# A change to a kernel

A Trainium2 kernel in raw Bass. Each change is traced through the code before it is run; then its result is given, and at the end why.

## The inputs

From the reference program:

~~~python
kernel_name = 'mk_hybrid_d1_jaxref_r8_850f54'
~~~

The reference program's inputs, by name, type and shape:

~~~text
L0_attn_a_x: float32 [2, 1024, 128]
L0_attn_a_norm_w: float32 [128]
L0_attn_a_in_w: float32 [512, 128]
L0_attn_a_in_b: float32 [512]
L0_attn_a_dwa_k: float32 [256, 1, 4]
L0_attn_a_dwa_b: float32 [256]
L0_attn_a_A: float32 [256, 16]
L0_attn_a_Bm: float32 [16, 256]
L0_attn_a_sym_k: float32 [256, 1, 9]
L0_attn_a_sym_b: float32 [256]
L0_attn_a_pw_w: float32 [256, 256]
L0_attn_a_pw_b: float32 [256]
L0_attn_a_ha_w: float32 [128, 256]
L0_attn_a_ha_b: float32 [128]
L0_attn_a_hb_w: float32 [128, 256]
L0_attn_a_hb_b: float32 [128]
L0_attn_a_fuse_w: float32 [256, 256]
L0_attn_a_fuse_b: float32 [256]
L0_attn_a_out_w: float32 [128, 256]
L0_attn_a_out_b: float32 [128]
L0_attn_b_qkv_w: float32 [384, 128]
L0_attn_b_qkv_b: float32 [384]
L0_attn_b_out_w: float32 [128, 128]
L0_attn_b_out_b: float32 [128]
L0_ffn_fast_b: float32 [16, 16]
L0_ffn_w_fc: float32 [512, 128]
L0_ffn_w_proj: float32 [128, 512]
L0_ffn_u: float32 [512, 16]
L0_ffn_v: float32 [16, 128]
L0_ffn_gate: float32 []
~~~

## The kernel

This version passes the check below. Parts that the changes do not touch are left out, as marked.

~~~python
from contextlib import ExitStack
import concourse.bass as bass
from concourse import mybir
F32 = mybir.dt.float32
BF16 = mybir.dt.bfloat16
ALU = mybir.AluOpType
ACT = mybir.ActivationFunctionType
AX = mybir.AxisListType
P = 128
B, L, D = 2, 1024, 128
NT = B * L // P
BT = L // P
CH = 512
NCH = B * L // CH
TC = CH // P
DI = 2 * D
KC = DI // P
DS = 16
DC = 4
KS = 9
PAD = 4
LP = L + 2 * PAD
HID = 512
KH = HID // P
RANK = 16
H, HD = 16, 8
QH = 4
GQ = H // QH
NQ = B * GQ
PARTS = 3
QK_ROWS = PARTS * PARTS * HD
SHIFT_ROW = QK_ROWS
ROWS = 96
NBUF = 3
VW = 32
EPS_LN, EPS_RMS = 1e-5, 1e-6
SCALE = float(HD) ** -0.5
STEPS = 2 * BT
NR = 3
NPB = 4
ORDER = "emememevm"
EBANKS = (0, 1, 3)
E_MORE = 24
MBANKS = (4, 5, 6, 7)
COPY_O_AFTER = 0
MS = ORDER.count("m")
HT = QH * TC
NU = 2 * HT
LEAD = 16
MQ = 2 * (NU + 2)
M0 = NU + LEAD
ROW_MAX_AT = 1
TURN_MAX_AT = 3
TURN_O_AT = 2
O_NUMBER = (TURN_O_AT * MS, (BT + TURN_O_AT) * MS + 2)
O_NUMBER_LAST = (TURN_O_AT * MS, NU - LEAD + 2)
O_LAST = M0 + (NQ - 1) * MQ + NU - LEAD + 3
STORED = 16 * 2 * PARTS
NEGATED = [NU + TURN_MAX_AT]
for n in range(NQ):
    for half in range(2):
        units = (half + 1) * NU - LEAD + TURN_MAX_AT * (n < NQ - 1)
        outputs = sum(units > at * MS for at in (TURN_O_AT, BT + TURN_O_AT))
        NEGATED.append(M0 + n * MQ + units + outputs + half)
PROJECT_AT = (11, 12)
SHIFT = 16 * PARTS
assert MQ % len(MBANKS) == 0 and M0 % len(MBANKS) == 0 and MS * BT == NU and LEAD % MS == 0
assert STEPS % NPB == 0 and QH * STEPS % len(EBANKS) == 1
IN_B, SYM_B, DWA_B, PW_B, HA_B, HB_B, FU_B, NORM, BQ, BK = 0, 4, 6, 8, 10, 11, 12, 14, 15, 16
NVEC = 17
TURN_MIX, TURN_F1, TURN_QKV, TURN_F2 = (NCH * i for i in range(4))
TOK_MIX, TOK_F1, TOK_V, TOK_AO, TOK_F2 = [0, 1, 2, 3], [4, 5, 7, 9], [6, 8, 10, 11], [12, 13, 14, 15], [16, 17, 18, 19]
VAR0 = (0, 1, 1 + NCH, 1 + 2 * NCH)
WIDE_IN = 0
IN_ORDER = [(0, 2), (0, 3), (1, 2), (1, 3), (0, 0), (0, 1), (1, 0), (1, 1)]
WIDE_Y = WIDE_IN + 4 * NCH
WIDE_F1 = WIDE_Y + KC * NCH
WIDE_QK = WIDE_F1 + KH * NCH
WIDE_F2 = WIDE_QK + 2 * NCH
def exp_bank(n0, e, last):
    if not last or e < E_MORE:
        return EBANKS[(n0 + e) % 3], 3
    ring = [EBANKS[(n0 + E_MORE + i) % 3] for i in range(3)] + [4, 5]
    return ring[(e - E_MORE) % 5], 3 if e < E_MORE + 5 else 5
def build(nc, ins, out):
    x_d, norm_w, in_w, in_b, dwa_k, dwa_b, A_d, Bm_d, sym_k, sym_b, pw_w, pw_b, ha_w, ha_b, hb_w, hb_b, \
        fuse_w, fuse_b, out_w, out_b, qkv_w, qkv_b, ao_w, ao_b, fb_d, wfc_d, wproj_d, u_d, v_d, gate_d = ins
    ctx = ExitStack()
    with ctx:
        def sb(name, shape, dt=F32):
            return ctx.enter_context(nc.sbuf_tensor(name, shape, dt))
        def sem(name):
            return ctx.enter_context(nc.semaphore(name))
# ... lines 94 to 114 left out
        aob_bc = sb("aob_bc", [P, D])
        ident = sb("ident", [P, P])
        vcol = sb("vcol", [P, NVEC])
        in_T = sb("in_T", [P, 4, D])
# ... lines 119 to 156 left out
        v_tok = us[:, :, :].rearrange("p b l -> p (b l)")[:, 0:NT * H * HD].rearrange("p (i d) -> p i d", i=NT)
        qt = [sb(f"qt{r}", [ROWS, 2, QH, CH], BF16)[:, :, :, :] for r in range(NBUF - 1)]
        kt = [sb(f"kt{r}", [ROWS, 2, QH, CH], BF16)[:, :, :, :] for r in range(NBUF - 1)]
        for i, buf in enumerate((qt, kt)):
            buf.append(val_h[0:ROWS, i * QH * L:(i + 1) * QH * L].rearrange("p (h j t) -> p h j t", h=2, j=QH))
        v4 = [sb(f"v4_{r}", [P, BT, QH, VW]) for r in range(NBUF)]
        ones_rows = xr[:, :, :].rearrange("p i d -> p (i d)").bitcast(BF16)[0:PARTS, :]
        pexp = [gate[:, 0, :, :], gate[:, 1, :, :], acc[:, 0, :, :], acc[:, 1, :, :]]
        pexp = [b.rearrange("p k l -> p (k l)").rearrange("p (j c) -> p j c", j=QH) for b in pexp]
        o_sb = sb("o_sb", [P, CH])
        o_rc = sb("o_rc", [P, TC, QH])
        attn = sb("attn", [P, NQ, HD, QH * BT])
        relu = gate_f[:, 0:NR * CH].rearrange("p (i c) -> p i c", i=NR)
        qk_r = gate_f[:, NR * CH:(NR + 2) * CH].rearrange("p (w c) -> p w c", w=2)
        attn_f = attn[:, :, :, :].rearrange("p n d w -> p (n d w)")
        qk_s = [attn_f[:, 0:PARTS * CH], gate_f[:, (NR + 2) * CH:(NR + 2 + PARTS) * CH]]
        qk_s = [b.bitcast(BF16).rearrange("p (w i c) -> p w i c", w=2, i=PARTS) for b in qk_s]
        u_rows = h[:, :, :].rearrange("p i d -> p (i d)").rearrange("p (b l) -> p b l", b=B)
        tap_bufs = [attn_f[:, i * CH:(i + 1) * CH] for i in range(4)]
        mx = sb("mx", [P, 2, HT, 2])
        mx_row = sb("mx_row", [P, HT])
        nm = sb("nm", [HT, P])
        nr = sb("nr", [HT, P])
        nm_s = sb("nm_s", [HT, PARTS, P], BF16)
        ps = [ctx.enter_context(nc.psum_tensor(f"ps{i}", [P, CH], F32)) for i in range(8)]
        def bank(i):
            return ps[i][:, :]
        def tap_buf(j):
            return tap_bufs[(j - 1) % 4]
        q_scr = nc.dram_tensor("q_scr", [PARTS, GQ * HD, NCH, QH, CH], BF16, kind="Internal").ap()
        k_scr = nc.dram_tensor("k_scr", [PARTS, GQ * HD, NCH, QH, CH], BF16, kind="Internal").ap()
        s_x = [sem(f"s_x{c}") for c in range(NCH)]
        s_w_in, s_w_taps, s_w_mix, s_vec = sem("s_w_in"), sem("s_w_taps"), sem("s_w_mix"), sem("s_vec")
        s_w_tern, s_w_ffn, s_w_att = sem("s_w_tern"), sem("s_w_ffn"), sem("s_w_att")
        ident_zero, ident_ready, pads_ready = sem("ident_zero"), sem("ident_ready"), sem("pads_ready")
        consts_ready, v4_zero, v4_ones = sem("consts_ready"), sem("v4_zero"), sem("v4_ones")
        dve_step, rc_ready, shift_step, xr_step = sem("dve_step"), sem("rc_ready"), sem("shift_step"), sem("xr_step")
        setup_mm, setup_ev, tern_ready, ua_ready = sem("setup_mm"), sem("setup_ev"), sem("tern_ready"), sem("ua_ready")
        us_in = [sem(f"us_in{b}") for b in range(B)]
        var_ready, std_ready, xn_ready = sem("var_ready"), sem("std_ready"), sem("xn_ready")
        xr_coef, xr_ready = sem("xr_coef"), sem("xr_ready")
        turn_mm, turned = sem("turn_mm"), sem("turned")
        wide_mm, wide_read = sem("wide_mm"), sem("wide_read")
        tok_mm, tok_read = sem("tok_mm"), sem("tok_read")
        u_mm, u_read, conv_done, silu_done = sem("u_mm"), sem("u_read"), sem("conv_done"), sem("silu_done")
        tap_ready, tap_added = sem("tap_ready"), sem("tap_added")
        sq_ready = sem("sq_ready")
        part0_ready, part1_ready, split_ready = sem("part0_ready"), sem("part1_ready"), sem("split_ready")
        scr_done = [sem(f"scr_done{i}") for i in range(2)]
        qk_in = [sem(f"qk_in{r}") for r in range(NBUF)]
        shift_in, v4_ready = sem("shift_in"), sem("v4_ready")
        exp_mm, exp_done, pv_mm = sem("exp_mm"), sem("exp_done"), sem("pv_mm")
        o_copied = sem("o_copied")
        m_mm, m_read, rows_ready, max_step = sem("m_mm"), sem("m_read"), sem("rows_ready"), sem("max_step")
        shift_split = sem("shift_split")
        attn_flat = sem("attn_flat")
        ao_biased, stored = sem("ao_biased"), sem("stored")
        x_src = x_d.rearrange("b (i p) d -> p (b i) d", p=P)
        out_dst = out.rearrange("b (i p) d -> p (b i) d", p=P)
        vectors = [(at, v.rearrange("(m p) -> m p", p=P)) for at, v in (
            (IN_B, in_b), (SYM_B, sym_b), (DWA_B, dwa_b), (PW_B, pw_b), (HA_B, ha_b), (HB_B, hb_b), (FU_B, fuse_b),
            (NORM, norm_w))]
        q_k_biases = [(at, qkv_b.rearrange("(a h w d) -> w a h d", a=1, w=3, d=HD)[w]) for at, w in ((BQ, 0), (BK, 1))]
        block = ctx.enter_context(nc.Block())
        @block.sync
        def _(sp):
            for c in range(NCH):
                sp.dma_start(x[:, TC * c:TC * c + TC, :], x_src[:, TC * c:TC * c + TC, :]).then_inc(s_x[c], 16)
            for at, v in vectors[5:]:
                sp.dma_start(vec_n[at:at + v.shape[0], :], v).then_inc(s_vec, 16)
            for at, v in q_k_biases:
                sp.dma_start(vec_n[at:at + 1, :].rearrange("a (h d) -> a h d", d=HD), v).then_inc(s_vec, 16)
            for dst, src in ((ksym[:, :, :], sym_k.rearrange("(k p) o t -> p k (o t)", p=P)),
                             (a_n[:, :, :], A_d.rearrange("(k p) s -> p k s", p=P)),
# ... lines 231 to 243 left out
            for b in range(B):
                sp.wait_ge(u_read, 2 * (b + 1))
                for t in range(DC):
                    at = PAD + 1 - t
                    sp.dma_start(us[32 * t:32 * t + 32, b, at:at + L],
                                 u_rows[32 * t:32 * t + 32, b, :]).then_inc(us_in[b], 16)
            def store_parts(c):
                for w, scr in ((0, q_scr), (1, k_scr)):
                    sp.wait_ge(split_ready, 2 * c + w + 1)
                    for i in range(PARTS):
                        sp.dma_start(scr[i, :, c, :, :].rearrange("x j t -> j x t"),
                                     qk_s[c % 2][:, w, i, :]).then_inc(scr_done[c % 2], 16)
            def load_quad(n):
                b, g = divmod(n, GQ)
                rows = slice(g * HD, (g + 1) * HD)
                for i in range(PARTS):
                    at = i * PARTS * HD
                    src = q_scr[i, rows, 2 * b:2 * b + 2, :, :].rearrange("d h j t -> d (h j t)")
                    dst = qt[n % NBUF][at:at + PARTS * HD, :, :, :].rearrange("x h j t -> x (h j t)")
                    sp.dma_start(dst, src.unsqueeze(0).broadcast_to([PARTS, HD, QH * L])).then_inc(qk_in[n % NBUF], 16)
                    src = k_scr[:, rows, 2 * b:2 * b + 2, :, :].rearrange("i d h j t -> i d (h j t)")
                    dst = kt[n % NBUF][at:at + PARTS * HD, :, :, :].rearrange("x h j t -> x (h j t)")
                    sp.dma_start(dst, src).then_inc(qk_in[n % NBUF], 16)
            def load_shift(hn):
                sp.wait_ge(shift_split, hn + 1)
                n, half = divmod(hn, 2)
                for i in range(PARTS):
                    dst = qt[n % NBUF][SHIFT_ROW + i:SHIFT_ROW + i + 1, half, :, :]
                    sp.dma_start(dst.rearrange("a j (k p) -> a (j k) p", p=P),
                                 nm_s[:, i, :]).then_inc(shift_in, 16)
            sp.wait_ge(consts_ready, 2 * NBUF + 1)
            for r in range(NBUF):
                sp.dma_start(kt[r][SHIFT_ROW:SHIFT_ROW + PARTS, :, :, :].rearrange("i h j t -> i (h j t)"),
                             ones_rows).then_inc(qk_in[r], 16)
            store_parts(0)
# ... lines 279 to 287 left out
            for n in range(NQ):
                if 1 <= n and n + 2 < NQ:
                    sp.wait_ge(exp_mm, STEPS * QH * n)
                    if n + 2 == GQ:
                        for i in range(2):
# ... lines 293 to 297 left out
            for c in range(NCH):
                sp.wait_ge(tok_read, TOK_F2[c] + 1)
                sp.dma_start(out_dst[:, TC * c:TC * c + TC, :], x[:, TC * c:TC * c + TC, :]).then_inc(stored, 16)
            sp.wait_ge(stored, 16 * NCH)
        @block.gpsimd
        def _(pool):
            pool.memset(ident[:, :], 0.0).then_inc(ident_zero, 1)
            pool.wait_ge(ident_zero, 1)
            pool.affine_select(out=ident[:, :], in_=ident[:, :], compare_op=ALU.not_equal, fill=1.0, base=0,
# ... lines 307 to 339 left out
            for r in range(NBUF):
                pool.memset(qt[r][64:ROWS, :, :, :].bitcast(F32), 0.0).then_inc(consts_ready, 1)
                pool.memset(kt[r][64:ROWS, :, :, :].bitcast(F32), 0.0).then_inc(consts_ready, 1)
            pool.wait_ge(consts_ready, 2 * NBUF)
            pool.memset(ones_rows, 1.0).then_inc(consts_ready, 1)
# ... lines 345 to 348 left out
            for c in range(NCH):
                tiles = slice(TC * c, TC * (c + 1))
                pool.wait_ge(xn_ready, NCH * 2 + c + 1)
                pool.tensor_tensor(x[:, tiles, :], x[:, tiles, :],
                                   aob_bc[:, :].unsqueeze(1).broadcast_to([P, TC, D]), ALU.add).then_inc(ao_biased, 1)
                for w in range(2):
                    pool.wait_ge(part1_ready, 2 * c + w + 1)
# ... lines 356 to 359 left out
            def quad_v(n):
                b, g = divmod(n, GQ)
                if n >= NBUF:
                    pool.wait_ge(pv_mm, STEPS * (n - NBUF + 1))
                src = v_tok[:, b * BT:(b + 1) * BT, :].rearrange("p c (j g d) -> p g c j d", g=GQ, d=HD)
                pool.tensor_copy(v4[n % NBUF][:, :, :, 0:HD], src[:, g, :, :, :]).then_inc(v4_ready, 1)
            def split_shift(hn):
                pool.wait_ge(m_read, NEGATED[hn] + 1)
                if hn:
                    pool.wait_ge(shift_in, hn * SHIFT)
                pool.tensor_copy(nm_s[:, 0, :], nm[:, :]).then_inc(shift_step, 1)
                pool.wait_ge(shift_step, hn * 3 + 1)
                pool.tensor_tensor(nr[:, :], nm[:, :], nm_s[:, 0, :], ALU.subtract).then_inc(shift_step, 1)
                pool.wait_ge(shift_step, hn * 3 + 2)
                pool.tensor_copy(nm_s[:, 1, :], nr[:, :]).then_inc(shift_step, 1)
                pool.wait_ge(shift_step, hn * 3 + 3)
                pool.tensor_tensor(nm_s[:, 2, :], nr[:, :], nm_s[:, 1, :], ALU.subtract).then_inc(shift_split, 1)
            for n in range(NBUF):
# ... lines 378 to 386 left out
        def _(act):
            act.dma_start(in_n[:, :, :], in_w.rearrange("(m p) d -> p m d", p=P)).then_inc(s_w_in, 16)
            for at, v in vectors[:5]:
                act.dma_start(vec_n[at:at + v.shape[0], :], v).then_inc(s_vec, 16)
            def root(f, lo, hi, k=0):
                act.activation(small[:, f, k + 1, lo:hi], small[:, f, k, lo:hi], ACT.Sqrt).then_inc(std_ready, 1)
            def turn_copy(i):
                c = i % NCH
                act.wait_ge(turn_mm, i + 1)
                act.activation(hT[:, c * CH:(c + 1) * CH], bank(i % 2), ACT.Copy).then_inc(turned, 1)
            def ev(k, dst, src, func=ACT.Copy, **kw):
                act.wait_ge(setup_mm, k)
                act.activation(dst, src, func, **kw).then_inc(setup_ev, 1)
            def flat(w):
                return w[:, :, :].rearrange("p m o -> p (m o)")
# ... lines 402 to 419 left out
            def causal_out(b):
                for q in range(2):
                    act.wait_ge(u_mm, 2 * b + q + 1)
                    act.activation(u_rows[:, b, q * CH:(q + 1) * CH], bank(6 + q), ACT.Copy).then_inc(u_read, 1)
            def tap(j):
                k, src = KC - 1, val[:, B - 1, KC - 1, j + CH:j + L]
                if j == 0:
                    act.activation(acc[:, B - 1, k, CH:L], src, ACT.Identity, scale=ksym[:, k, 0:1],
                                   bias=vcol[:, SYM_B + k:SYM_B + k + 1]).then_inc(tap_ready, 1)
                else:
                    if j > 4:
                        act.wait_ge(tap_added, j - 4)
                    act.activation(tap_buf(j), src, ACT.Identity, scale=ksym[:, k, j:j + 1]).then_inc(tap_ready, 1)
            def silu(b):
                for k in range(KC):
                    if (b, k) == (B - 1, KC - 1):
                        act.wait_ge(tap_added, KS - 1)
                        act.wait_ge(conv_done, 2 * KC * B - 1)
                    else:
                        act.wait_ge(conv_done, 2 * (KC * b + k + 1))
                    act.activation(acc[:, b, k, :], acc[:, b, k, :], ACT.Silu).then_inc(silu_done, 1)
# ... lines 441 to 479 left out
            def stds(f, c):
                act.wait_ge(var_ready, VAR0[f] + c + 1)
                root(f, TC * c, TC * (c + 1))
            def first_parts(c):
                for w in range(2):
                    i = WIDE_QK + 2 * c + w
                    act.wait_ge(wide_mm, i + 1)
                    if c >= 2:
                        act.wait_ge(scr_done[c % 2], STORED * (c // 2))
                    act.activation(qk_s[c % 2][:, w, 0, :], bank(2 + i % 4), ACT.Identity,
                                   bias=vcol[:, BQ + w:BQ + w + 1]).then_inc(part0_ready, 1)
            def second_parts(c):
                for w in range(2):
                    act.wait_ge(wide_read, WIDE_QK + 2 * c + w + 1)
                    act.activation(qk_s[c % 2][:, w, 1, :], qk_r[:, w, :], ACT.Copy).then_inc(part1_ready, 1)
            def rectify(c, wide0, sq0):
                for m in range(KH):
                    i, n = wide0 + KH * c + m, KH * c + m
                    act.wait_ge(wide_mm, i + 1)
                    if sq0 + n >= NR:
                        act.wait_ge(sq_ready, sq0 + n - NR + 1)
                    act.activation(relu[:, n % NR, :], bank(2 + i % 4), ACT.Relu).then_inc(wide_read, 1)
# ... lines 502 to 528 left out
            second_parts(3)
            def copy_o(hn, turned_at):
                act.wait_ge(pv_mm, hn * BT + BT)
                if turned_at is not None:
                    act.wait_ge(m_mm, turned_at)
                act.activation(o_sb[:, :], bank(2), ACT.Copy).then_inc(o_copied, 1)
            def quad(n0, trip, first, last):
                n = trip * NBUF + n0
                for s in range(STEPS):
                    if not (first and s < NPB):
                        act.wait_ge(pv_mm, n * STEPS + (s - NPB + 1))
                    for j in range(QH):
                        act.wait_ge(exp_mm, n * (STEPS * QH) + (s * QH + j + 1))
                        act.activation(pexp[s % NPB][:, j, :], bank(exp_bank(n0, s * QH + j, last)[0]), ACT.Exp,
                                       scale=SCALE).then_inc(exp_done, 1)
                        if s == 1 and j == COPY_O_AFTER and not first:
                            copy_o(n * 2 - 1, n * MQ + (M0 - MQ + O_NUMBER[1] + 1))
                        if s == BT + 1 and j == COPY_O_AFTER:
                            copy_o(n * 2, None if first else n * MQ + (M0 + O_NUMBER[0] + 1))
# ... lines 548 to 564 left out
        def _(dve):
            steps = [0]
            def settled(ins):
                steps[0] += 1
                ins.then_inc(dve_step, 1)
                dve.wait_ge(dve_step, steps[0])
# ... lines 571 to 583 left out
            def chunk_stats(f, c):
                stats(f, TC * c, TC * (c + 1))
            def norm(f, c):
                lo, hi = TC * c, TC * (c + 1)
                dve.wait_ge(std_ready, VAR0[f] + c + 1)
                settled(dve.reciprocal(small[:, f, 2, lo:hi], small[:, f, 1, lo:hi]))
                settled(dve.scalar_tensor_tensor(out=small[:, f, 3, lo:hi], in0=mv[:, f, lo:hi, 0], scalar=-1.0,
                                                 in1=small[:, f, 2, lo:hi], op0=ALU.mult, op1=ALU.mult))
                for i in range(lo, hi):
                    ins = dve.tensor_scalar(h[:, i, :], x[:, i, :], small[:, f, 2, i:i + 1],
                                            small[:, f, 3, i:i + 1], ALU.mult, ALU.add)
                    if i == hi - 1:
                        ins.then_inc(xn_ready, 1)
# ... lines 597 to 613 left out
            for c in range(NCH):
# ... lines 615 to 618 left out
                if c == 1:
                    dve.tensor_scalar(xr_c[:, :], small[:, 0, 4, :], 1.0, None, ALU.add).then_inc(xr_coef, 1)
                    dve.scalar_tensor_tensor(out=small[:, 0, 6, :], in0=mv[:, 0, :, 0], scalar=-1.0,
                                             in1=small[:, 0, 4, :], op0=ALU.mult, op1=ALU.mult).then_inc(xr_coef, 1)
# ... lines 623 to 631 left out
            dve.tensor_reduce(sc[:, 0, 0:KH], wfc, AX.X, ALU.add,
                              apply_absolute_value=True).then_inc(dve_step, 1)
            steps[0] += 1
            settled(dve.tensor_reduce(sc[:, 0, KH:KH + 1], wpr_n[:, :], AX.X, ALU.add, apply_absolute_value=True))
            dve.tensor_scalar(sc[:, 1, 0:KH], sc[:, 0, 0:KH], 1.0 / D, 1e-5, ALU.mult, ALU.max).then_inc(dve_step, 1)
            steps[0] += 1
            settled(dve.tensor_scalar(sc[:, 1, KH:KH + 1], sc[:, 0, KH:KH + 1], 1.0 / HID, 1e-5, ALU.mult, ALU.max))
            dve.tensor_scalar(sc[:, 2, :], sc[:, 1, :], 0.5, None, ALU.mult).then_inc(dve_step, 1)
            dve.tensor_scalar(sc[:, 3, :], sc[:, 1, :], -0.5, None, ALU.mult).then_inc(dve_step, 1)
            steps[0] += 2
            dve.wait_ge(dve_step, steps[0])
# ... lines 643 to 655 left out
            def conv(b, streams):
                tap = {}
                for j in range(KS):
                    for k, lo, w in streams:
                        src, dst = val[:, b, k, j + lo:j + lo + w], acc[:, b, k, lo:lo + w]
                        if j == 0:
                            ins = dve.tensor_scalar(dst, src, ksym[:, k, 0:1], vcol[:, SYM_B + k:SYM_B + k + 1],
                                                    ALU.mult, ALU.add)
                        else:
                            dve.wait_ge(dve_step, tap[k, lo])
                            ins = dve.scalar_tensor_tensor(out=dst, in0=src, scalar=ksym[:, k, j:j + 1], in1=dst,
                                                           op0=ALU.mult, op1=ALU.add)
                        if j < KS - 1:
                            steps[0] += 1
                            tap[k, lo] = steps[0]
                            ins.then_inc(dve_step, 1)
                        else:
                            ins.then_inc(conv_done, 2 * w // L)
            def gated(b):
                for q in range(2):
                    for m in range(KC):
                        i = WIDE_Y + (2 * b + q) * KC + m
                        dve.wait_ge(wide_mm, i + 1)
                        dve.scalar_tensor_tensor(out=gate[:, b, m, q * CH:(q + 1) * CH], in0=bank(2 + i % 4),
                                                 scalar=cb[:, m:m + 1], in1=gate[:, b, m, q * CH:(q + 1) * CH],
                                                 op0=ALU.add, op1=ALU.mult).then_inc(wide_read, 1)
            def mixed(c):
                dve.wait_ge(tok_mm, TOK_MIX[c] + 1)
                dve.wait_ge(xr_ready, TC * (c + 1))
                add_tokens(TOK_MIX, c, xr)
            def add_tokens(tok, c, base):
                tiles = slice(TC * c, TC * (c + 1))
                dve.tensor_tensor(x[:, tiles, :].rearrange("p i d -> p (i d)"), bank(6 + tok[c] % 2),
                                  base[:, tiles, :].rearrange("p i d -> p (i d)"), ALU.add).then_inc(tok_read, 1)
            dve.wait_ge(setup_ev, 1)
            dve.wait_ge(wide_read, WIDE_IN + 4)
# ... lines 692 to 698 left out
            def squares(c, wide0, tok):
                for m in range(KH):
                    i = wide0 + KH * c + m
                    dve.wait_ge(wide_read, i + 1)
                    if c >= 2 and m == 0:
                        dve.wait_ge(tok_mm, tok[c - 2] + 1)
                    r = relu[:, (KH * c + m) % NR, :]
                    dve.tensor_tensor(r2_buf[:, c % 2, m, :], r, r, ALU.mult).then_inc(sq_ready, 1)
            def take_tokens(tok, c):
                dve.wait_ge(tok_mm, tok[c] + 1)
                add_tokens(tok, c, x)
            def qkv_out(c):
                tiles = slice(TC * c, TC * (c + 1))
                for w in range(2):
                    i = WIDE_QK + 2 * c + w
                    dve.wait_ge(part0_ready, 2 * c + w + 1)
                    if c:
                        dve.wait_ge(split_ready, 2 * (c - 1) + w + 1)
                    dve.scalar_tensor_tensor(out=qk_r[:, w, :], in0=bank(2 + i % 4),
                                             scalar=vcol[:, BQ + w:BQ + w + 1], in1=qk_s[c % 2][:, w, 0, :],
                                             op0=ALU.add, op1=ALU.subtract).then_inc(wide_read, 1)
                dve.wait_ge(tok_mm, TOK_V[c] + 1)
                dve.tensor_tensor(v_tok[:, tiles, :], bank(6 + TOK_V[c] % 2).rearrange("p (i d) -> p i d", d=D),
                                  bv_bc[:, :].unsqueeze(1).broadcast_to([P, TC, D]), ALU.add).then_inc(tok_read, 1)
            def mix_stats(c):
                dve.wait_ge(tok_read, TOK_MIX[c] + 1)
                chunk_stats(1, c)
# ... lines 726 to 735 left out
            squares(0, WIDE_F1, TOK_F1)
            norm(1, 3)
            for c in range(NCH):
                if c + 1 < NCH:
                    squares(c + 1, WIDE_F1, TOK_F1)
                if c >= 2:
                    qkv_out(c - 2)
                take_tokens(TOK_F1, c)
                dve.wait_ge(tok_read, TOK_F1[c] + 1)
                chunk_stats(2, c)
                norm(2, c)
            qkv_out(2)
            qkv_out(3)
            def unit_max(half, u, i, k):
                dve.wait_ge(m_mm, i + 1)
                dve.tensor_reduce(mx[:, half, u // 2, u % 2:u % 2 + 1], bank(MBANKS[k % 4]), AX.X,
                                  ALU.max).then_inc(m_read, 1)
            def row_max(half, i):
                dve.wait_ge(m_read, i)
                dve.tensor_tensor(mx_row[:, :], mx[:, half, :, 0], mx[:, half, :, 1], ALU.max).then_inc(rows_ready, 1)
            def negate(hn, i, k):
                dve.wait_ge(m_mm, i + 1)
                if not isinstance(hn, int) or hn >= 1:
                    dve.wait_ge(shift_split, hn)
                dve.tensor_scalar(nm[:, :], bank(MBANKS[k % 4])[0:HT, 0:P], -1.0, None,
                                  ALU.mult).then_inc(m_read, 1)
            def norm_o(n, half, i, k):
                dve.wait_ge(m_read, i)
                dve.wait_ge(m_mm, i + 1)
                o = bank(MBANKS[k % 4]).rearrange("p (c j w) -> p c j w", c=TC, j=QH)
                dve.reciprocal(o_rc[:, :, :], o[:, :, :, HD]).then_inc(rc_ready, 1)
                dve.wait_ge(rc_ready, n * 2 + (half + 1))
                quad_out = attn[:, n, :, :] if isinstance(n, int) else attn[:, bass.ds(n, 1), :, :].rearrange(
                    "p a d w -> p (a d) w")
                dst = quad_out.rearrange("p d (j c) -> p c j d", j=QH)[:, TC * half:TC * (half + 1), :, :]
                dve.tensor_tensor(dst, o[:, :, :, 0:HD], o_rc[:, :, :].unsqueeze(3).broadcast_to([P, TC, QH, HD]),
                                  ALU.mult).then_inc(m_read, 1)
            def maxima(hn, half, u, i, k, exist):
                if u == ROW_MAX_AT:
                    row_max(1 - half, i - u if exist else i)
                if u == TURN_MAX_AT:
                    negate(hn - 1, i, k)
                    i, k = i + 1, k + 1
                if exist:
                    unit_max(half, u, i, k)
                    k = k + 1
                return k
            def flatten(c, quads):
                b, q = divmod(c, 2)
                dst = h[:, TC * c:TC * (c + 1), :].rearrange("p d (j g w) -> p g d j w", j=QH, g=GQ)
                for g in quads:
                    src = attn[:, GQ * b + g, TC * q:TC * (q + 1), :].rearrange("p d (j w) -> p d j w", j=QH)
                    dve.tensor_copy(dst[:, g, :, :, :], src).then_inc(attn_flat, 1)
            def projected(c):
                dve.wait_ge(ao_biased, c + 1)
                take_tokens(TOK_AO, c)
                dve.wait_ge(tok_read, TOK_AO[c] + 1)
                chunk_stats(3, c)
            def quad(n, first, last):
                base = n * MQ + M0
                k = 1 if first else 0
                for s in range(STEPS):
                    half = s // BT
                    if s % BT == TURN_O_AT and not (first and half == 0):
                        norm_o(n if half else n - 1, 1 - half, base + k, k)
                        k += 1
                        if last and half:
                            projected(0)
                            projected(1)
                    if last and s == BT:
                        dve.wait_ge(m_read, base + k)
                        for c, quads in ((0, range(GQ)), (1, range(GQ)), (2, range(GQ - 1)), (3, range(GQ - 1))):
                            flatten(c, quads)
                    for m in range(MS):
                        h, u = divmod(NU + LEAD + s * MS + m, NU)
                        if not (last and h > 2):
                            k = maxima(n * 2 + h, h % 2, u, base + k, k, not (last and h == 2))
            for u in range(NU):
                unit_max(0, u, u, u)
            k = NU
            for u in range(LEAD):
                k = maxima(1, 1, u, k, k, True)
            quad(0, True, False)
            with dve.Fori(0, 2) as i:
                for q in range(NBUF):
                    quad(i * NBUF + (1 + q), False, False)
            quad(NQ - 1, False, True)
            norm_o(NQ - 1, 1, O_LAST, O_LAST)
            dve.wait_ge(m_read, O_LAST + 1)
            flatten(2, [GQ - 1])
            flatten(3, [GQ - 1])
# ... lines 827 to 838 left out
        def _(pe):
            pe.wait_ge(ident_ready, 1)
            pe.wait_ge(s_vec, 16 * 10)
            pe.transpose(bank(0)[:, 0:NVEC], vec_n[:, :], ident[0:NVEC, 0:NVEC]).then_inc(setup_mm, 1)
            pe.wait_ge(s_w_in, 16)
            for m in range(4):
                mm = pe.transpose(bank(1)[:, m * P:(m + 1) * P], in_n[:, m, :], ident[:, :])
            mm.then_inc(setup_mm, 1)
            def turn(i, src):
                if i >= 2:
                    pe.wait_ge(turned, i - 1)
                for t in range(TC):
                    mm = pe.transpose(bank(i % 2)[:, t * P:(t + 1) * P], src(t), ident[:, :])
                mm.then_inc(turn_mm, 1)
            def turn_h(f, i):
                c = i % NCH
                pe.wait_ge(xn_ready, f * NCH + c + 1)
                turn(i, lambda t: h[:, TC * c + t, :])
            def wide(i, pairs):
                if i >= 4:
                    pe.wait_ge(wide_read, i - 3)
                for k, (w, a) in enumerate(pairs):
                    mm = pe.matmul(bank(2 + i % 4), w, a, start=(k == 0), stop=(k == len(pairs) - 1))
                mm.then_inc(wide_mm, 1)
            def tokens(i, pairs):
                if i >= 2:
                    pe.wait_ge(tok_read, i - 1)
                for t in range(TC):
                    group = pairs(t)
                    for k, (a, w) in enumerate(group):
                        mm = pe.matmul(bank(6 + i % 2)[:, t * P:(t + 1) * P], a, w,
                                       start=(k == 0), stop=(k == len(group) - 1))
                mm.then_inc(tok_mm, 1)
            def causal(b):
                for q in range(2):
                    if b:
                        pe.wait_ge(u_read, 2 * (b - 1) + q + 1)
                    for k in range(KC):
                        mm = pe.matmul(bank(6 + q), ua[:, k, :], val[:, b, k, PAD + q * CH:PAD + (q + 1) * CH],
                                       start=(k == 0), stop=(k == KC - 1))
                    mm.then_inc(u_mm, 1)
            def y_mm(b, q, blocks=range(KC)):
                pe.wait_ge(us_in[b], 16 * DC)
                for m in blocks:
                    cols = slice(q * CH, (q + 1) * CH)
                    wide(WIDE_Y + (2 * b + q) * KC + m,
                         [(wb_T[:, k, m * P:(m + 1) * P], acc[:, b, k, cols]) for k in range(KC)]
                         + [(g_T[:, m * P:(m + 1) * P], us[:, b, PAD + q * CH:PAD + (q + 1) * CH])])
# ... lines 887 to 914 left out
            for w in range(3):
                pe.transpose(bank(5)[:, w * P:(w + 1) * P], qkv_n[:, w, :], ident[:, :])
            pe.transpose(bank(5)[:, 3 * P:4 * P], ao_n[:, :], ident[:, :]).then_inc(setup_mm, 1)
            causal(1)
            pe.wait_ge(u_read, 2 * B)
# ... lines 920 to 934 left out
            pe.wait_ge(setup_ev, 7)
            pe.matmul(bank(1)[0:RANK, :], fb_n[:, :], u_T[:, :], start=True, stop=True).then_inc(setup_mm, 1)
            for k in range(KC):
                mm = pe.matmul(bank(4)[0:DS, 0:1], a_n[:, k, :], vcol[:, DWA_B + k:DWA_B + k + 1],
# ... lines 939 to 941 left out
            for k in range(KC):
                mm = pe.matmul(bank(2)[:, k * DI:(k + 1) * DI], xy[:, k * P:(k + 1) * P], fu_T[:, 1, :],
                               start=True, stop=True)
            mm.then_inc(setup_mm, 1)
            pe.wait_ge(setup_ev, 12)
            pe.matmul(bank(3)[:, 0:DI], y1rep[:, :], fu_T[:, 0, :], start=True, stop=True).then_inc(setup_mm, 1)
            pe.wait_ge(setup_ev, 14)
            pe.wait_ge(silu_done, KC)
            y_mm(0, 0, [0])
            pe.matmul(bank(6), v_n[:, :], z_s[:, :], start=True, stop=False)
            for m in range(KH):
                mm = pe.matmul(bank(6)[:, m * P:(m + 1) * P], tern_fc[:, m, :], ident[:, :], start=False,
                               stop=(m == KH - 1))
            mm.then_inc(setup_mm, 1)
            y_mm(0, 0, [1])
            for k in range(KC):
                mm = pe.matmul(bank(0)[:, k:k + 1], bm_n[:, k * P:(k + 1) * P], v1[:, :], start=True, stop=True)
            mm.then_inc(setup_mm, 1)
            for k in range(KC):
# ... lines 961 to 971 left out
            for o in range(KC):
                pe.matmul(bank(0)[:, o:o + 1], fu_T[:, 0, o * P:(o + 1) * P], v3[:, :], start=True, stop=False)
                mm = pe.matmul(bank(0)[:, o:o + 1], fu_T[:, 1, o * P:(o + 1) * P], w1[:, :], start=False, stop=True)
            mm.then_inc(setup_mm, 1)
            pe.wait_ge(setup_ev, 20)
# ... lines 977 to 988 left out
            def fc(c, turn0, wide0):
                pe.wait_ge(turned, turn0 + c + 1)
                for m in range(KH):
                    wide(wide0 + KH * c + m, [(fc_T[:, m * P:(m + 1) * P], hT[:, c * CH:(c + 1) * CH])])
            def proj(c, sq0, tok):
                pe.wait_ge(sq_ready, sq0 + KH * (c + 1))
                tokens(tok[c], lambda t: [(r2_buf[:, c % 2, m, t * P:(t + 1) * P], wp_T[:, m, :])
                                            for m in range(KH)])
            def qk(c):
                pe.wait_ge(turned, TURN_QKV + c + 1)
                for w in range(2):
                    wide(WIDE_QK + 2 * c + w, [(att_T[:, w, :], hT[:, c * CH:(c + 1) * CH])])
            def v(c):
                tokens(TOK_V[c], lambda t: [(hT[:, c * CH + t * P:c * CH + (t + 1) * P], att_T[:, 2, :])])
# ... lines 1003 to 1010 left out
            fc(3, TURN_F1, WIDE_F1)
            qk(0)
            v(0)
            turn_h(2, TURN_QKV + 1)
            proj(2, 0, TOK_F1)
            qk(1)
            v(1)
            proj(3, 0, TOK_F1)
            turn_h(2, TURN_QKV + 2)
            qk(2)
            v(2)
            turn_h(2, TURN_QKV + 3)
            qk(3)
            v(3)
            def m_free(i):
                if not isinstance(i, int) or i >= len(MBANKS):
                    pe.wait_ge(m_read, i - (len(MBANKS) - 1))
            def max_mm(r, half, u, i, k):
                (j, c), keys = divmod(u // 2, TC), u % 2
                m_free(i)
                pe.matmul(bank(MBANKS[k % 4]), qt[r][0:QK_ROWS, half, j, c * P:(c + 1) * P],
                          kt[r][0:QK_ROWS, keys, j, :], start=True, stop=True).then_inc(m_mm, 1)
            def turn_max(hn, i, k):
                pe.wait_ge(rows_ready, hn + 1)
                m_free(i)
                pe.transpose(bank(MBANKS[k % 4])[0:HT, 0:P], mx_row[:, :], ident[:, :]).then_inc(m_mm, 1)
            def turn_o(hn, i, k):
                pe.wait_ge(o_copied, hn + 1)
                m_free(i)
                for t in range(TC):
                    mm = pe.transpose(bank(MBANKS[k % 4])[:, t * P:(t + 1) * P], o_sb[:, t * P:(t + 1) * P],
                                      ident[:, :])
                mm.then_inc(m_mm, 1)
            def pv(r, n, s):
                pe.wait_ge(exp_done, n * (STEPS * QH) + QH * (s + 1))
                if s == 0:
                    pe.wait_ge(v4_ready, n + 1)
                hn = n * 2 + s // BT
                if s % BT == 0 and not (isinstance(n, int) and hn == 0):
                    pe.wait_ge(o_copied, hn)
                for j in range(QH):
                    mm = pe.matmul(bank(2)[VW * j:VW * (j + 1), :], v4[r][:, s % BT, j, :], pexp[s % NPB][:, j, :],
                                   start=(s % BT == 0), stop=(s % BT == BT - 1), tile_position=(0, VW * j))
                mm.then_inc(pv_mm, 1)
            def loads(n0, trip):
                return (trip + n0 // NBUF + 1) * (16 * 2 * PARTS) + 16
            def project(c):
                pe.wait_ge(attn_flat, (GQ, 2 * GQ, 4 * GQ - 1, 4 * GQ)[c])
                tokens(TOK_AO[c], lambda t: [(h[:, TC * c + t, :], att_T[:, 3, :])])
            def quad(n0, trip, first, last):
                n = trip * NBUF + n0
                r, nxt, prev = n0 % NBUF, (n0 + 1) % NBUF, (n0 - 1) % NBUF
                base = n * MQ + M0
                k = 1 if first else 0
                for s in range(STEPS):
                    half, tile = divmod(s, BT)
                    j = 0
                    if tile == 0:
                        pe.wait_ge(shift_in, (n * 2 + half) * SHIFT + SHIFT)
                    if tile == TURN_O_AT and not (first and half == 0):
                        turn_o(n * 2 + half - 1, base + k, k)
                        k += 1
                    if last and s * QH == E_MORE:
                        pe.wait_ge(m_read, base + k)
                    if last and s in PROJECT_AT:
                        pe.wait_ge(m_read, base + k)
                        project(PROJECT_AT.index(s))
                    for at, kind in enumerate(ORDER):
                        if kind == "e":
                            e = s * QH + j
                            at_bank, behind = exp_bank(n0, e, last)
                            if not first or e >= behind:
                                pe.wait_ge(exp_done, n * (STEPS * QH) + (e - behind + 1))
                            keys = kt[r][:, tile // TC, j, tile % TC * P:(tile % TC + 1) * P]
                            pe.matmul(bank(at_bank), keys,
                                      qt[r][:, half, j, :], start=True, stop=True).then_inc(exp_mm, 1)
                            j += 1
                        elif kind == "v" and s:
                            pv(r, n, s - 1)
                        elif kind == "v" and not first:
                            pv(prev, n - 1, STEPS - 1)
                        elif kind == "m":
                            h, u = divmod(NU + LEAD + s * MS + ORDER[:at].count("m"), NU)
                            if u == TURN_MAX_AT and not (last and h > 2):
                                turn_max(n * 2 + h - 1, base + k, k)
                                k += 1
                            if last and h >= 2:
                                continue
                            if h == 2 and u == 0:
                                pe.wait_ge(qk_in[nxt], loads(n0 + 1, trip))
                            max_mm(nxt if h >= 2 else r, h % 2, u, base + k, k)
                            k += 1
            pe.wait_ge(turned, TURN_QKV + NCH)
            pe.wait_ge(wide_read, WIDE_QK + 2 * NCH)
            pe.wait_ge(tok_read, TOK_V[-1] + 1)
            pe.wait_ge(qk_in[0], loads(0, 0))
            k = 0
            for u in range(NU + LEAD):
                if u == NU + TURN_MAX_AT:
                    turn_max(0, k, k)
                    k += 1
                max_mm(0, u // NU, u % NU, k, k)
                k += 1
            quad(0, 0, True, False)
            with pe.Fori(0, 2) as i:
                for q in range(NBUF):
                    quad(1 + q, i, False, False)
            quad(NQ - 1, 0, False, True)
            pv((NQ - 1) % NBUF, NQ - 1, STEPS - 1)
            pe.wait_ge(tok_read, TOK_AO[1] + 1)
            turn_o(2 * NQ - 1, O_LAST, O_LAST)
            project(2)
            turn_h(3, TURN_F2)
            project(3)
            turn_h(3, TURN_F2 + 1)
            fc(0, TURN_F2, WIDE_F2)
            for c in range(NCH):
# ... lines 1128 to 1132 left out
_INS = ['L0_attn_a_x', 'L0_attn_a_norm_w', 'L0_attn_a_in_w', 'L0_attn_a_in_b', 'L0_attn_a_dwa_k', 'L0_attn_a_dwa_b',
# ... lines 1134 to 1138 left out
def kernel(**inputs):
# ... lines 1140 to 1144 left out
    for name in _INS:
# ... lines 1146 to 1149 left out
        args.append(nc.dram_tensor(f"in_{name}", a.shape, mybir.dt.from_np(a.dtype), kind="ExternalInput").ap())
    out = nc.dram_tensor("out", (B, L, D), F32, kind="ExternalOutput").ap()
    build(nc, args, out)
    r = run_bass_kernel_spmd(nc, [arrays], core_ids=[0])
    return r.results[0]["out"]
~~~

## The check

Each version is built for the chip and then run in the instruction-level simulator with its race detector on. The run must end, and the outputs must be finite and agree with the reference within bounds. A version can fail by a data race, a semaphore race, a deadlock, NaN or inf, wrong values, a read of memory that it has not written, or a refusal by the build. The simulator fills memory that was never written with NaN and refuses most reads of bytes that still belong to an earlier tile. The race detector takes semaphore waits and drains, with what follows from them, as order. Queue order serves between TensorE's matmuls and transposes, except in the row-tile case below; on another engine it does not order a compute instruction's write after an earlier compute instruction's read, whatever the distance. It also counts as data races, when nothing orders them, two engines on one PSUM bank and 32-partition quadrant, reads included; two matmuls from different row tiles of one tiling mode into one bank and quadrant; and two Pool instructions in which different Q7 cores both read or both write the same 16 partitions, the cores being counted from each operand's start partition. A wait on an engine's compute instruction covers its earlier compute instructions. Most reads of SBUF or PSUM bytes last written under another tensor's name are refused, padding included.

## Change 1, to the kernel above

~~~diff
--- before.py
+++ after.py
@@ -41,16 +41,15 @@
 ORDER = "emememevm"
 EBANKS = (0, 1, 3)
 E_MORE = 24
-MBANKS = (4, 5, 6, 7)
+MRING = 2
 COPY_O_AFTER = 0
-MS = ORDER.count("m")
+MS = ORDER.count("m") // 2
 HT = QH * TC
-NU = 2 * HT
-LEAD = 16
+NU = HT
+LEAD = 8
 MQ = 2 * (NU + 2)
 M0 = NU + LEAD
-ROW_MAX_AT = 1
-TURN_MAX_AT = 3
+TURN_MAX_AT = 2
 TURN_O_AT = 2
 O_NUMBER = (TURN_O_AT * MS, (BT + TURN_O_AT) * MS + 2)
 O_NUMBER_LAST = (TURN_O_AT * MS, NU - LEAD + 2)
@@ -64,7 +63,7 @@
         NEGATED.append(M0 + n * MQ + units + outputs + half)
 PROJECT_AT = (11, 12)
 SHIFT = 16 * PARTS
-assert MQ % len(MBANKS) == 0 and M0 % len(MBANKS) == 0 and MS * BT == NU and LEAD % MS == 0
+assert MQ % MRING == 0 and M0 % MRING == 0 and MS * BT == NU and LEAD % MS == 0
 assert STEPS % NPB == 0 and QH * STEPS % len(EBANKS) == 1
 IN_B, SYM_B, DWA_B, PW_B, HA_B, HB_B, FU_B, NORM, BQ, BK = 0, 4, 6, 8, 10, 11, 12, 14, 15, 16
 NVEC = 17
@@ -173,14 +172,16 @@
         qk_s = [b.bitcast(BF16).rearrange("p (w i c) -> p w i c", w=2, i=PARTS) for b in qk_s]
         u_rows = h[:, :, :].rearrange("p i d -> p (i d)").rearrange("p (b l) -> p b l", b=B)
         tap_bufs = [attn_f[:, i * CH:(i + 1) * CH] for i in range(4)]
-        mx = sb("mx", [P, 2, HT, 2])
-        mx_row = sb("mx_row", [P, HT])
+        mx = sb("mx", [P, 2, HT])
         nm = sb("nm", [HT, P])
         nr = sb("nr", [HT, P])
         nm_s = sb("nm_s", [HT, PARTS, P], BF16)
-        ps = [ctx.enter_context(nc.psum_tensor(f"ps{i}", [P, CH], F32)) for i in range(8)]
+        ps = [ctx.enter_context(nc.psum_tensor(f"ps{i}", [P, CH], F32)) for i in range(4)]
+        pm = [ctx.enter_context(nc.psum_tensor(f"pm{i}", [P, 2 * CH], F32)) for i in range(MRING)]
         def bank(i):
-            return ps[i][:, :]
+            return ps[i][:, :] if i < 4 else pm[(i - 4) // 2][:, (i % 2) * CH:(i % 2 + 1) * CH]
+        def m_bank(k, keys=0):
+            return pm[k % MRING][:, keys * CH:(keys + 1) * CH]
         def tap_buf(j):
             return tap_bufs[(j - 1) % 4]
         q_scr = nc.dram_tensor("q_scr", [PARTS, GQ * HD, NCH, QH, CH], BF16, kind="Internal").ap()
@@ -207,7 +208,7 @@
         shift_in, v4_ready = sem("shift_in"), sem("v4_ready")
         exp_mm, exp_done, pv_mm = sem("exp_mm"), sem("exp_done"), sem("pv_mm")
         o_copied = sem("o_copied")
-        m_mm, m_read, rows_ready, max_step = sem("m_mm"), sem("m_read"), sem("rows_ready"), sem("max_step")
+        m_mm, m_read = sem("m_mm"), sem("m_read")
         shift_split = sem("shift_split")
         attn_flat = sem("attn_flat")
         ao_biased, stored = sem("ao_biased"), sem("stored")
@@ -748,21 +749,17 @@
             qkv_out(3)
             def unit_max(half, u, i, k):
                 dve.wait_ge(m_mm, i + 1)
-                dve.tensor_reduce(mx[:, half, u // 2, u % 2:u % 2 + 1], bank(MBANKS[k % 4]), AX.X,
-                                  ALU.max).then_inc(m_read, 1)
-            def row_max(half, i):
-                dve.wait_ge(m_read, i)
-                dve.tensor_tensor(mx_row[:, :], mx[:, half, :, 0], mx[:, half, :, 1], ALU.max).then_inc(rows_ready, 1)
+                dve.tensor_reduce(mx[:, half, u:u + 1], pm[k % MRING][:, :], AX.X, ALU.max).then_inc(m_read, 1)
             def negate(hn, i, k):
                 dve.wait_ge(m_mm, i + 1)
                 if not isinstance(hn, int) or hn >= 1:
                     dve.wait_ge(shift_split, hn)
-                dve.tensor_scalar(nm[:, :], bank(MBANKS[k % 4])[0:HT, 0:P], -1.0, None,
+                dve.tensor_scalar(nm[:, :], m_bank(k)[0:HT, 0:P], -1.0, None,
                                   ALU.mult).then_inc(m_read, 1)
             def norm_o(n, half, i, k):
                 dve.wait_ge(m_read, i)
                 dve.wait_ge(m_mm, i + 1)
-                o = bank(MBANKS[k % 4]).rearrange("p (c j w) -> p c j w", c=TC, j=QH)
+                o = m_bank(k).rearrange("p (c j w) -> p c j w", c=TC, j=QH)
                 dve.reciprocal(o_rc[:, :, :], o[:, :, :, HD]).then_inc(rc_ready, 1)
                 dve.wait_ge(rc_ready, n * 2 + (half + 1))
                 quad_out = attn[:, n, :, :] if isinstance(n, int) else attn[:, bass.ds(n, 1), :, :].rearrange(
@@ -771,8 +768,6 @@
                 dve.tensor_tensor(dst, o[:, :, :, 0:HD], o_rc[:, :, :].unsqueeze(3).broadcast_to([P, TC, QH, HD]),
                                   ALU.mult).then_inc(m_read, 1)
             def maxima(hn, half, u, i, k, exist):
-                if u == ROW_MAX_AT:
-                    row_max(1 - half, i - u if exist else i)
                 if u == TURN_MAX_AT:
                     negate(hn - 1, i, k)
                     i, k = i + 1, k + 1
@@ -1023,22 +1018,25 @@
             qk(3)
             v(3)
             def m_free(i):
-                if not isinstance(i, int) or i >= len(MBANKS):
-                    pe.wait_ge(m_read, i - (len(MBANKS) - 1))
-            def max_mm(r, half, u, i, k):
-                (j, c), keys = divmod(u // 2, TC), u % 2
+                if not isinstance(i, int) or i >= MRING:
+                    pe.wait_ge(m_read, i - (MRING - 1))
+            def max_mm(r, half, u, keys, i, k):
+                j, c = divmod(u, TC)
+                if keys == 0:
+                    m_free(i)
+                mm = pe.matmul(m_bank(k, keys), qt[r][0:QK_ROWS, half, j, c * P:(c + 1) * P],
+                               kt[r][0:QK_ROWS, keys, j, :], start=True, stop=True)
+                if keys:
+                    mm.then_inc(m_mm, 1)
+            def turn_max(half, behind, i, k):
+                pe.wait_ge(m_read, i - behind)
                 m_free(i)
-                pe.matmul(bank(MBANKS[k % 4]), qt[r][0:QK_ROWS, half, j, c * P:(c + 1) * P],
-                          kt[r][0:QK_ROWS, keys, j, :], start=True, stop=True).then_inc(m_mm, 1)
-            def turn_max(hn, i, k):
-                pe.wait_ge(rows_ready, hn + 1)
-                m_free(i)
-                pe.transpose(bank(MBANKS[k % 4])[0:HT, 0:P], mx_row[:, :], ident[:, :]).then_inc(m_mm, 1)
+                pe.transpose(m_bank(k)[0:HT, 0:P], mx[:, half, :], ident[:, :]).then_inc(m_mm, 1)
             def turn_o(hn, i, k):
                 pe.wait_ge(o_copied, hn + 1)
                 m_free(i)
                 for t in range(TC):
-                    mm = pe.transpose(bank(MBANKS[k % 4])[:, t * P:(t + 1) * P], o_sb[:, t * P:(t + 1) * P],
+                    mm = pe.transpose(m_bank(k)[:, t * P:(t + 1) * P], o_sb[:, t * P:(t + 1) * P],
                                       ident[:, :])
                 mm.then_inc(m_mm, 1)
             def pv(r, n, s):
@@ -1090,16 +1088,17 @@
                         elif kind == "v" and not first:
                             pv(prev, n - 1, STEPS - 1)
                         elif kind == "m":
-                            h, u = divmod(NU + LEAD + s * MS + ORDER[:at].count("m"), NU)
-                            if u == TURN_MAX_AT and not (last and h > 2):
-                                turn_max(n * 2 + h - 1, base + k, k)
+                            pair, keys = divmod(ORDER[:at].count("m"), 2)
+                            h, u = divmod(NU + LEAD + s * MS + pair, NU)
+                            if u == TURN_MAX_AT and not keys and not (last and h > 2):
+                                turn_max((h - 1) % 2, 0 if last and h == 2 else u, base + k, k)
                                 k += 1
                             if last and h >= 2:
                                 continue
-                            if h == 2 and u == 0:
+                            if h == 2 and u == 0 and not keys:
                                 pe.wait_ge(qk_in[nxt], loads(n0 + 1, trip))
-                            max_mm(nxt if h >= 2 else r, h % 2, u, base + k, k)
-                            k += 1
+                            max_mm(nxt if h >= 2 else r, h % 2, u, keys, base + k, k)
+                            k += keys
             pe.wait_ge(turned, TURN_QKV + NCH)
             pe.wait_ge(wide_read, WIDE_QK + 2 * NCH)
             pe.wait_ge(tok_read, TOK_V[-1] + 1)
@@ -1107,9 +1106,10 @@
             k = 0
             for u in range(NU + LEAD):
                 if u == NU + TURN_MAX_AT:
-                    turn_max(0, k, k)
+                    turn_max(0, TURN_MAX_AT, k, k)
                     k += 1
-                max_mm(0, u // NU, u % NU, k, k)
+                for keys in range(2):
+                    max_mm(0, u // NU, u % NU, keys, k, k)
                 k += 1
             quad(0, 0, True, False)
             with pe.Fori(0, 2) as i:
~~~

### Trace

1. The diff, hunk by hunk.
- Constants: `MBANKS` becomes `MRING = 2`; `MS`, `NU` and `LEAD` halve; `TURN_MAX_AT` goes from 3 to 2; `ROW_MAX_AT` goes.
- The assert tests `MRING`.
- `mx` becomes [P, 2, HT]; `mx_row` goes. PSUM becomes four one-bank `ps` and two two-bank `pm`. `bank(4..7)` map into `pm`; `m_bank` is new.
- Semaphores `rows_ready` and `max_step` go.
- DVE: `unit_max` reduces 1024 columns; `row_max` goes; `negate` and `norm_o` read `m_bank(k)`.
- PE: `m_free` uses the ring of 2; `max_mm` takes `keys`; `turn_max` waits on `m_read` and reads `mx`; `turn_o` writes `m_bank(k)`.
- PE quad: the m slots pair up. The lead-in loops over keys.

2. Constants. HT = 16, MS = 4 // 2 = 2, NU = 16, LEAD = 8, MQ = 36, M0 = 24. The assert holds: 36 % 2 = 0, 24 % 2 = 0, 2 * 8 = 16, 8 % 2 = 0. `O_NUMBER` = (4, 22), `O_NUMBER_LAST` = (4, 10), `O_LAST` = 24 + 252 + 11 = 287.

3. Do PE and DVE number the items alike? Lead-in: units 0..17 take k = 0..17, `turn_max` takes 18, and the remaining six units take 19..24. That leaves 25 = M0 + 1, which matches `k = 1 if first`. DVE counts 16 units, then eight `maxima` with one `negate` at 18, which also gives 25.
A middle quad: s = 0, 1 give k 0..3; `turn_o` 4; s = 2, 3 give 5..8; s = 4 gives 9, 10; s = 5 starts with `turn_max` at 11. s = 10 begins with k = 22, s = 13 has `turn_max` at 29, and s = 15 ends at 36 = MQ. `NEGATED` gives M0 + 36n + 11 and + 29, the same numbers; entry 0 is 18. The counts agree.

4. Is `mx` complete when PE transposes it? `pe.wait_ge(m_read, i - behind)` with behind = 2: the current half's units 0 and 1 are items i-2 and i-1, so the previous half ends at item i-3, whose read raises `m_read` to i-2. In the lead-in, i = 18 waits for 16, which is unit 15. In the last quad at h = 2 there are no new units, so behind = 0 waits for all items before i. Closed by that wait.

5. Can DVE overwrite `mx` while PE still transposes it? Half X is next written one half later, and DVE first runs `negate`, whose `dve.wait_ge(m_mm, i + 1)` covers the transpose. Meanwhile unit_max writes the other half index. The waits removed with `row_max` were `m_read` and `rows_ready`; step 4's wait replaces them.

6. Ring reuse in ordinary quads. `m_free(i)` waits for `m_read` at i - 1, that is, item i - 2 read, which held slot i % 2. `max_mm` calls it only for keys = 0; keys = 1 writes the second bank of the same item, and only that one increments `m_mm`. TensorE matmuls complete in program order according to the Trainium skill's TensorE page, so one increment covers both. DVE's reduce reads both banks after it. No conflict here.

7. PSUM space and legality. 4 * 2 KiB + 2 * 4 KiB = 16 KiB per partition, exactly full. Each `pm` starts at a multiple of 4 KiB if allocated in order, so each 512-column matmul stays in one bank. The reduce has one PSUM input. The transpose output is [16, 128] from [128, 16]. All of this is legal.

8. Can a hang arise? Item i needs item i - 2 read, and DVE's read of it needs only a matmul already issued. The `copy_o` waits use k = 4, 22 and, in the last quad (those lines are left out), presumably 10; its `turn_o` counts are consistent with that. `shift_in` for half 1 needs the negate at s = 5, before s = 8; the next quad's needs s = 13. No cycle appears.

9. The last quad, where banks 4 and 5 are lent to the scores: `ring = [...] + [4, 5]` from e = 24. By the new `bank`, both 4 and 5 lie in `pm[0]`. PE waits `m_read` at base + k at s = 6, which clears earlier items. Does a later item use `pm[0]`?
Count k with n = 7: s = 0, 1 give 4; `turn_o` at s = 2 takes 4; s = 2, 3 take 5..8; `turn_max` at s = 5 takes 9; so `turn_o` at s = 10 has k = 10. base = 276, and `m_bank(10)` = `pm[10 % 2]` = `pm[0]`, keys 0, which is bank 4. Under the old constants the count was 18 and 18 % 4 = 2, bank 6, outside the lent pair.

10. Does any wait separate them? Bank 4 serves e with (e - 24) % 5 = 3: e = 27, 32, 37, 42. At the start of s = 10 PE has issued e up to 39. Its waits so far: e = 39 needs `exp_done` for e = 34; `pv` of s = 8 needs exps through e = 35; `turn_o` needs `o_copied` at 15, and ACT issues that copy (`s == BT + 1 and j == COPY_O_AFTER`) right after exp 36. None covers exp 37, which ACT issues after the copy. `m_free` waits only on DVE reads, through item 284.
So the transposes into bank 4 and ACT's read of bank 4 for e = 37 are unordered: a write after a read with no wait, on the same bank and all quadrants.

11. The other side: in s = 10, e = 42 writes bank 4 after waiting only for exp 37. The DVE `norm_o` read of item 286 in bank 4 raises `m_read`, which PE next waits on at s = 11 in `PROJECT_AT`. So that matmul is also unordered with DVE's reciprocal and multiply.
Item 287 is odd, so it uses `pm[1]`, bank 6, and does not meet the lent banks.

12. Weighing. The numbering, the maxima and the space close. Steps 10 and 11 show two unordered accesses to one PSUM bank, set by static indices, so the missing order exists on every schedule. Wrong values could follow, but the race detector meets the missing order itself. The forecast is a data race on bank 4 in the last quad.

Verdict before the run: it fails with a data race (chance of passing: 4 in 100).

### Result

The version failed with a data race.

~~~text
PsumBankConflict: PSUM bank conflict (core 0): PE WRITE(pm0) and the earlier Activation READ(pm0) both use PSUM bank 4, partitions 0-31, and nothing orders them: the earlier instruction is Activation instruction #616 and engine PE is only synchronized with Activation instructions through #615.
Prior Instruction I-2022 : ACT Activation wait:S[exp_mm]>=486 out=[dt.float32@gate_set+2560:[[4096, 128], [1, 512]]] in=[dt.float32@pm0_set:[[1024, 128], [1, 512]], 0, 0.3535533905932738, 0] func=ActivationFunctionType.Exp  update:S[exp_done]++1
Current Instruction I-6120 :  PE Matmult wait:S[m_read]>=285 out=[dt.float32@pm0_set:[[1024, 128], [1, 128]]] in=[dt.float32@ident_set:[[128, 128], [1, 128]], dt.float32@o_sb_set:[[512, 128], [1, 128]]] start_tensor_calc=True stop_tensor_calc=True is_transpose=True tile_size=(128, 128) tile_position=(0, 0) 
~~~

## Trying a fix

Steps 9 to 11 found it: `exp_mm` >= 486 marks exp 37, and the PE write waiting on `m_read` >= 285 is item 286's `turn_o`. A repair must place item 286 outside lent banks 4 and 5, for PE and DVE alike; lending 6 and 7 would meet `project`.

~~~diff
--- before.py
+++ after.py
@@ -793,5 +793,5 @@
                     half = s // BT
                     if s % BT == TURN_O_AT and not (first and half == 0):
-                        norm_o(n if half else n - 1, 1 - half, base + k, k)
+                        norm_o(n if half else n - 1, 1 - half, base + k, k + (last and half))
                         k += 1
                         if last and half:
@@ -1067,5 +1067,5 @@
                         pe.wait_ge(shift_in, (n * 2 + half) * SHIFT + SHIFT)
                     if tile == TURN_O_AT and not (first and half == 0):
-                        turn_o(n * 2 + half - 1, base + k, k)
+                        turn_o(n * 2 + half - 1, base + k, k + (last and half))
                         k += 1
                     if last and s * QH == E_MORE:
~~~

Item 286 moves to bank 6 on both engines, and its count is unchanged. Item 285 held `pm[1]`, but PE's wait for 286 at s = 6 covers its read. `project(0)` reuses bank 6 after waiting for 287; item 287 returns there after `tok_read` has covered `projected`, and `project(2)` follows `attn_flat`, which follows `norm_o`. The remaining risk is a fault later in the run, in the left-out tail. Chance of passing: 90 in 100.

The patched version passed the check.

The pass confirms that item 286 in bank 6, on PE and DVE alike, leaves no conflict that the check finds; the patched version was not run on a chip. It cures the fault, adds no wait and keeps the whole change. `m_free` for item 286 stops at item 284, but the wait at s = 6 covers item 285's release. The try's "must" is too strong: waits in both directions could order the accesses to bank 4. `exp_bank` is another place: lending bank 5 alone, in a ring of four. Neither was run.

## Why change 1 failed

The rule comes from the race detector and from the Trainium skill's PSUM page: two engines must not touch one bank and quadrant together. On a chip the page gives an error and wrong data, and the transposes can overwrite scores not yet read. In the starting kernel the ring of four protected these lines: this item had k = 18, and 18 % 4 picked bank 6, which is not lent.

The trace in hindsight. The forecast was right, and by the real cause. Steps 9 and 10 decided it, and the message names the pair that they found.

Step 8's "needs only a matmul already issued" is too short: `negate` also waits on `shift_split`, but only for the previous half's split, and the patched version did not hang.

Step 11's second conflict, e = 42 writing bank 4 against DVE's read of item 286, follows from the code, but the run stopped before showing it. The patched version lacks it, since the item sits in bank 6. Step 8 also guessed at left-out lines ("presumably 10"); the pass is consistent with that guess. The message's bank 4 for `pm0` agrees with step 7's allocation order, and the later pass bears out the numbering in the simulator.

To carry over. When a ring of PSUM buffers is resized or its items renumbered, recompute the bank of every item that falls while some of the ring's banks are lent to another user, and look for waits in both directions: before the item is written, on that user's reads, and before that user writes the bank again, on the item's reads.
